# A change to a kernel

A Trainium2 kernel in raw Bass. Each change is traced through the code before it is run; then its result is given, and at the end why.

## The inputs

The reference program's inputs, by name, type and shape:

~~~text
L0_attn_x: float32 [4, 256, 256]
L0_attn_norm1_w: float32 [256]
L0_attn_left_W: float32 [256, 256]
L0_attn_left_b: float32 [256]
L0_attn_right_W: float32 [256, 256]
L0_attn_right_b: float32 [256]
L0_attn_conv_w: float32 [4, 256]
L0_attn_conv_b: float32 [256]
L0_attn_ga_W: float32 [256, 256]
L0_attn_ga_b: float32 [256]
L0_attn_gx_W: float32 [256, 256]
L0_attn_gx_b: float32 [256]
L0_attn_a_param: float32 [256]
L0_attn_out_W: float32 [256, 256]
L0_attn_out_b: float32 [256]
L0_attn_norm2_w: float32 [256]
L0_attn_up1_W: float32 [256, 768]
L0_attn_up1_b: float32 [768]
L0_attn_up2_W: float32 [256, 768]
L0_attn_up2_b: float32 [768]
L0_attn_down_W: float32 [768, 256]
L0_attn_down_b: float32 [256]
L0_ffn_gate_w: float32 [256, 8]
L0_ffn_w1: float32 [8, 256, 1024]
L0_ffn_b1: float32 [8, 1024]
L0_ffn_w2: float32 [8, 1024, 256]
L0_ffn_b2: float32 [8, 256]
L0_c: float32 [4, 256]
L0_wmod: float32 [256, 1536]
~~~

## The kernel

This version passes the check below. Parts that the changes do not touch are left out, as marked.

~~~python
from contextlib import ExitStack
import concourse.bass as bass
from concourse import mybir
ALU = mybir.AluOpType
ACT = mybir.ActivationFunctionType
F32 = mybir.dt.float32
F32R = mybir.dt.float32r
I32 = mybir.dt.int32
BF16 = mybir.dt.bfloat16
P = 128
HT = 512
CAP = 320
class Order:
    def __init__(self):
        self.filled, self.drained, self.at, self.next = [0] * 8, [0] * 8, {}, 0
    def take(self, key, drains=1, bank=None):
        b = self.next if bank is None else bank
        self.next = (b + 1) % 8
        self.filled[b] += 1
        self.at[key] = (b, self.filled[b], self.drained[b])
        self.drained[b] += drains
    def loop(self, key, bank):
        self.at[key] = (bank, self.filled[bank], self.drained[bank])
class Steps:
    def __init__(self, engine, sem):
        self.engine, self.sem, self.n = engine, sem, 0
    def mark(self, ins):
        ins.then_inc(self.sem, 1)
        self.n += 1
        return self.n
    def need(self, n):
        self.engine.wait_ge(self.sem, n)
    def link(self, ins):
        self.need(self.mark(ins))
def adaln_block(nc, I, out):
    B, S, D = I["L0_attn_x"].shape
    H = I["L0_attn_left_W"].shape[1]
    F = I["L0_attn_up1_W"].shape[1]
    _, E = I["L0_ffn_gate_w"].shape
    FE = I["L0_ffn_w1"].shape[2]
    T = B * S
    NH = T // HT
    TT = T // P
    TH = HT // P
    BH = HT // S
    KD, KH, KF, KE = D // P, H // P, F // P, FE // P
    TAPS = I["L0_attn_conv_w"].shape[0]
    PAD = TAPS - 1
# ... lines 49 to 57 left out
    order = Order()
    for key in ["cT", "mod_a", ("xh", 0, 0), ("xh", 0, 1), ("ms", 0), "vec", ("rb", 0), ("xh", 1, 0), ("xh", 1, 1)]:
        order.take(key, drains=2 if key[0] in ("xh", "rb") else 1)
# ... lines 61 to 71 left out
    def take_out(hf):
        for dt in range(KD):
            order.take(("out", hf, dt))
# ... lines 75 to 88 stand in the diff
    def take_down(hf):
# ... lines 90 to 118 left out
    take_up(1, 1)
    take_up(1, 2)
# ... lines 121 to 133 stand in the diff
    order.take(("busy", 1), drains=0)
    take_xh2(1)
    order.take(("logits", 1), drains=2)
# ... lines 137 to 145 left out
    with ctx:
        sem = lambda n: ctx.enter_context(nc.semaphore(n))
        bank = [ctx.enter_context(nc.psum_tensor(f"bank{b}", [P, HT], F32)) for b in range(8)]
        filled = [sem(f"bank_filled{b}") for b in range(8)]
        drained = [sem(f"bank_drained{b}") for b in range(8)]
        SA, CA, GA, SB, CB, GB = range(6)
        top = [(nc.sbuf_base + 31) // 32 * 32]
        def at(name, off, shape, dt=F32):
            return nc.alloc_sbuf_tensor_at(name, [P, *shape], dt, offset=off)
        def region(size):
            off = top[0]
            top[0] += (size + 31) // 32 * 32
            return off
        def new(name, shape, dt=F32):
            n = 4
            for s in shape:
                n *= s
            return at(name, region(n), shape, dt)
        ident = new("ident", [P])
        rows = new("rows", [P])
        rows_e = new("rows_e", [P])
        cols = new("cols", [NV])
        b1c = new("b1c", [E * KE])
        b1_now = new("b1_now", [KE])
        mod = new("mod", [2 * 5, B])
        gbb = new("gbb", [B, D])
        small = new("small", [64])
        c_row = new("c_row", [D])
        cT = new("cT", [KD, B])
# ... lines 175 to 182 left out
        before = new("before", [E, E])
        earlier, all_ones = new("earlier", [P], BF16), new("all_ones", [P], BF16)
# ... lines 185 to 194 stand in the diff
        o_xT = top[0]
        xT = new("xT", [KD, T])
# ... lines 197 to 204 left out
        raw_a = new("raw_a", [len(first), KD, D])
# ... lines 206 to 214 left out
        x_tok, x2_tok = at("x_tok", o_x, [TT, D]), at("x2_tok", o_x, [TT, D])
        o_r1 = region(2 * KF * T * 4)
        TB = KD * T * 4
# ... lines 218 to 228 left out
        wmod = at("wmod", o_r1 + 4 * TB, [KD, GB * D])
# ... lines 230 to 237 stand in the diff
        e1_hi, e1_lo = at("e1_hi", o_wm, [KD, FE], F32R), at("e1_lo", o_wm + EB, [KD, FE], F32R)
# ... lines 239 to 242 left out
        biases = at("biases", o_r1, [TT, D])
# ... lines 244 to 250 stand in the diff
            w1_hi.append(at(f"w1_hi{s}", o, [KD, FE], F32R))
            w1_lo.append(at(f"w1_lo{s}", o + EB, [KD, FE], F32R))
        for s, o in enumerate((o_n, o_wm + 2 * EB)):
# ... lines 254 to 266 stand in the diff
        xe_hi = [at(f"xe_hi{s}", o_c + 2 * s * CB4, [KD, CAP], F32R) for s in range(2)]
        xe_lo = [at(f"xe_lo{s}", o_c + (4 + 2 * s) * CB4, [KD, CAP], F32R) for s in range(2)]
        xe_tok = [at(f"xe_tok{s}", o_c + 8 * CB4 + s * ST * D * 4, [ST, D]) for s in range(2)]
        assert 12 * CB4 + 2 * ST * D * 4 <= 12 * HB and 2 * ST * D * 4 <= 4 * BH * (S + PAD) * 4
        y_tok = [at(f"y_tok{s}", o_rbuf + s * ST * D * 4, [ST, D]) for s in range(2)]
# ... lines 272 to 285 stand in the diff
        vec_in, c_in, ffn_in = sem("vec_in"), sem("c_in"), sem("ffn_in")
        wmod_in, wmod2_in, wmod3_in, vec2_in = sem("wmod_in"), sem("wmod2_in"), sem("wmod3_in"), sem("vec2_in")
        a_in = [sem(f"a_in_{n}") for n, _ in first]
        m_in = [sem(f"m_in_{n}") for n in second]
        wm_hi_done, wm_lo_done = sem("wm_hi_done"), sem("wm_lo_done")
        par_in, softplus_done = sem("par_in"), sem("softplus_done")
# ... lines 292 to 297 left out
        conv_done = sem("conv_done")
# ... lines 299 to 302 left out
        h2_hi, h2_lo = sem("h2_hi"), sem("h2_lo")
# ... lines 304 to 318 stand in the diff
        e2_hi_done, e2_lo_done = sem("e2_hi_done"), sem("e2_lo_done")
        eg_hi_done, eg_lo_done = sem("eg_hi_done"), sem("eg_lo_done")
        stored = sem("stored")
# ... lines 322 to 333 stand in the diff
            return engine.value_load(overflow[0:1, 0:1], min_val=0, max_val=1)
        def load_vectors(engine, some, done):
# ... lines 336 to 341 left out
        def _(sp):
# ... lines 343 to 361 left out
            def load_w1(e):
                sp.dma_start(e_raw1[:].rearrange("p (e k n) -> p e k n", e=1, k=KD), w1v[:, bass.ds(e, 1)]).then_inc(raw1_in, 16)
            def load_w2(e):
                sp.dma_start(e_raw2[:].rearrange("p (e k n) -> p e k n", e=1, k=KE), w2v[:, bass.ds(e, 1)]).then_inc(raw2_in, 16)
# ... lines 366 to 374 stand in the diff
            with sp.If(ov == 0):
                def rows_of(buf, e, room):
# ... lines 377 to 398 stand in the diff
                        sp.wait_ge(filled[b5], turned + e + 2)
                        load_x(e + 3)
                        sp.wait_ge(w1_lo_done, e + 3)
                        load_w1(e + 3)
# ... lines 403 to 414 stand in the diff
                    sp.wait_ge(b_scattered[hf], 16 * TH)
# ... lines 416 to 431 left out
        def _(pe):
            def begin(key):
                b, _, need = order.at[key]
                if need:
                    pe.wait_ge(drained[b], need)
                return b, bank[b]
            def end(ins, b):
                ins.then_inc(filled[b], 1)
            def until_drained(key, times=1):
                b, _, before_ = order.at[key]
                pe.wait_ge(drained[b], before_ + times)
            def transposes(key, src, n, rows_, step=P):
                b, ps = begin(key)
                for j in range(n):
                    ins = nc.tensor.transpose(ps[:, j * step:j * step + rows_], src(j), ident[0:rows_, 0:rows_])
                end(ins, b)
# ... lines 448 to 514 left out
            def stay_busy(key, w, n):
                b, ps = begin(key)
                for k in range(n):
                    ins = nc.tensor.matmul(ps[:], w[:, 0:P], w[:, 0:HT], start=True, stop=True)
                end(ins, b)
# ... lines 520 to 541 left out
            side("right", 0, 1)
# ... lines 543 to 564 stand in the diff
                pe.wait_ge(n_lo_done, KD * (hf + 1))
                product(("up1", hf, m), wm(0, KD)(m), split_of(n_hi, n_lo, hf), KD)
                product(("up2", hf, m), wm(1, KD)(m), split_of(n_hi, n_lo, hf), KD)
            def down(hf, dts=range(KD)):
                wm_ready(3)
                pe.wait_ge(v_hi_done, KF * (hf + 1))
                pe.wait_ge(v_lo_done, KF * (hf + 1))
                for dt in dts:
                    product(("down", hf, dt), wm(2, KF)(dt), split_of(v_hi, v_lo, hf), KF)
# ... lines 574 to 597 left out
            def places(hf):
                pe.wait_ge(consts2_done, 3)
                pe.wait_ge(sel_done, hf + 1)
                sel = sel_16
# ... lines 602 to 605 left out
                for t in range(t0 + TH - 1):
                    a = max(t + 1 - t0, 0)
                    n = TH + 1 - a
                    ins = nc.tensor.matmul(ps[:, a * E:(a + n) * E].rearrange("p (t e) -> p t e", e=E), all_ones[:],
# ... lines 610 to 616 stand in the diff
                end(ins, b)
            def second_biases(hf):
                until_drained(("cwT", hf))
# ... lines 620 to 638 left out
            up(1, 1)
            up(1, 2)
# ... lines 641 to 653 stand in the diff
            pe.wait_ge(w1_hi_done, 1)
            stay_busy(("busy", 1), w1_hi[0].rearrange("p k n -> p (k n)"), 6)
# ... lines 656 to 662 left out
            def all_experts():
                pe.wait_ge(h2_hi, NH * KD)
                pe.wait_ge(h2_lo, NH * KD)
                with pe.Fori(0, E) as e:
                    pe.wait_ge(e1_hi_done, e + 1)
                    pe.wait_ge(e1_lo_done, e + 1)
                    for n in range(NH * KE):
                        hf, f = n // KE, n % KE
                        b, _, need = order.at[("s1", n % 4)]
# ... lines 672 to 723 left out
            with pe.If(ov == 0):
                for j in range(2):
                    b, _, need = order.at[("rest", j)]
# ... lines 727 to 740 left out
        def _(act):
            def full(key):
                b, n, _ = order.at[key]
                act.wait_ge(filled[b], n)
                return b, bank[b]
            def until_drained(key, times=1):
                b, _, before_ = order.at[key]
# ... lines 748 to 760 stand in the diff
            def ln_root(n):
                hf = (n - 1) % NH
# ... lines 763 to 769 left out
            def mean_root(key, hf):
                b, ps = full(key)
                nc.scalar.activation(rms[:, hf, :], ps[:, 0:TH], ACT.Sqrt, bias=eps_rms, scale=1.0 / D).then_inc(drained[b], 1)
            def hi_of_n(hf, key):
                for dt in range(KD):
# ... lines 775 to 780 stand in the diff
            act.dma_start(b2_row[0:E, :], I["L0_ffn_b2"]).then_inc(ffn_in, 16)
# ... lines 782 to 831 left out
            for m in range(KH):
# ... lines 833 to 840 stand in the diff
                until_drained(("up2", n // KF, n % KF))
                nc.scalar.activation(v_hi[:, n % KF, hs[n // KF]], v_tile[n % 4], ACT.Copy).then_inc(v_hi_done, 1)
# ... lines 843 to 849 left out
            def keep_x2(hf):
                for p in range(2):
                    until_drained(("x2t", hf, p))
                    b, ps = full(("x2t", hf, p))
                    nc.scalar.activation(x2_tok[:, hf * TH + 2 * p:hf * TH + 2 * p + 2, :], ps[:].rearrange("p (q d) -> p q d", q=2),
                                         ACT.Copy).then_inc(drained[b], 1)
# ... lines 856 to 862 stand in the diff
                nc.scalar.activation(rt[:, 1, ts, :], rt[:, 0, ts, :], ACT.Exp).then_inc(exp_done, 1)
# ... lines 864 to 966 left out
        def _(dve):
            st = Steps(dve, dve_step)
            def full(key):
                b, n, _ = order.at[key]
                dve.wait_ge(filled[b], n)
                return b, bank[b]
            def until_drained(key, times=1):
                b, _, before_ = order.at[key]
                dve.wait_ge(drained[b], before_ + times)
            hs = [slice(h * HT, (h + 1) * HT) for h in range(NH)]
            nc.vector.memset(small[:, 0:1], 1.0).then_inc(consts_done, 1)
            nc.vector.memset(small[:, 1:2], 1e-5)
# ... lines 979 to 985 stand in the diff
# ... lines 986 to 991 left out
            def ln_apply(tile, dst, n, empties=None, first=0):
# ... lines 993 to 999 left out
# ... lines 1000 to 1009 stand in the diff
            ln_stats(x_tiles(0))
# ... lines 1011 to 1016 stand in the diff
                st.link(nc.vector.reciprocal(lru[:, 2, :], lru[:, 2, :]))
                st.link(nc.vector.tensor_tensor(lru[:, 2, :], lru[:, 2, :], lru[:, 1, :], ALU.mult))
# ... lines 1019 to 1050 left out
            def rms_apply(key, hf, src, w):
# ... lines 1052 to 1054 left out
                for dt in range(KD):
                    ins = nc.vector.scalar_tensor_tensor(out=xn[:, dt, hs[hf]], in0=hT[:, dt, hs[hf]], scalar=C(w, dt), in1=ps[:],
# ... lines 1057 to 1059 left out
            def rms_lo(key, hf, n):
                b, _, _ = order.at[key]
                for dt in range(KD):
                    dve.wait_ge(n_hi_done, KD * (n - 1) + dt + 1)
                    ins = nc.vector.tensor_tensor(n_lo[:, dt, hs[hf]], xn[:, dt, hs[hf]], n_hi[:, dt, hs[hf]].bitcast(F32), ALU.subtract)
# ... lines 1065 to 1073 left out
            def conv(n):
                hf, m = n // KH, n % KH
                until_drained(("right", hf, m), 2)
                for k in range(PAD):
                    ins = nc.vector.scalar_tensor_tensor(
# ... lines 1079 to 1096 left out
            def bounded(g, s1, s2):
                st.mark(nc.vector.tensor_scalar(s1, g, 0.0, 2.0, ALU.is_ge, ALU.mult))
                st.link(nc.vector.tensor_scalar(s2, g, -1.0, None, ALU.mult))
# ... lines 1100 to 1108 stand in the diff
                for k in range(hf * KH, (hf + 1) * KH):
                    until_drained(("gate", hf, k % KH, 1))
# ... lines 1111 to 1131 left out
            b, ps = full("mod_b")
# ... lines 1133 to 1138 stand in the diff
            st.need(inputs(1))
# ... lines 1140 to 1143 left out
            recur(2)
# ... lines 1145 to 1155 stand in the diff
                b, ps = full(("up2", hf, m))
                if n >= 4:
                    dve.wait_ge(v_lo_done, n - 3)
                nc.vector.scalar_tensor_tensor(out=v_tile[n % 4], in0=ps[:], scalar=C("up2_b", m), in1=g_tile[n % 4],
                                               op0=ALU.add, op1=ALU.mult).then_inc(drained[b], 1)
            def x2_of(hf):
                for dt in range(KD):
# ... lines 1163 to 1166 left out
                    for q in range(BH):
                        bb = hf * BH + q
                        xs = xT[:, dt, bb * S:(bb + 1) * S]
                        ins = nc.vector.scalar_tensor_tensor(out=xs, in0=tmp[:, 2 + dt, q * S:(q + 1) * S], scalar=M(GA, dt, bb), in1=xs,
# ... lines 1171 to 1191 left out
            big, high, both = small[:, 24:24 + TT], small[:, 40:40 + TT], small[:, 48:48 + TT]
            def across(v):
                return v.rearrange("p (t e) -> p t e", e=1).to_broadcast([P, TH, E])
            def choose(hf):
                ts = slice(hf * TH, (hf + 1) * TH)
# ... lines 1197 to 1210 left out
                sel = rt[:, 6, ts, :]
                nc.vector.tensor_scalar(sel_16[:, ts, :], rank, 2.0, None, ALU.is_lt).then_inc(sel_done, 1)
                st.link(nc.vector.tensor_scalar(sel, rank, 2.0, None, ALU.is_lt))
# ... lines 1214 to 1219 stand in the diff
                b, ps = full(("places", hf))
# ... lines 1221 to 1224 left out
                slot, sel = rt[:, 7, ts, :], rt[:, 6, ts, :]
# ... lines 1226 to 1228 left out
                until_drained(("places", hf))
                st.link(nc.vector.tensor_tensor(slot, slot, sel, ALU.mult))
                st.mark(nc.vector.tensor_reduce(high[:, ts], slot, mybir.AxisListType.X, ALU.max))
# ... lines 1232 to 1252 stand in the diff
                                        ALU.subtract).then_inc(w1_lo_done, 1)
# ... lines 1254 to 1257 left out
            for n in range(KF + 1):
# ... lines 1259 to 1263 left out
                if n == 3:
                    rms_apply(("rb2", 1), 1, ("out", 1), "norm2_w")
# ... lines 1266 to 1288 stand in the diff
            until_drained(("xr", 1, 0))
            until_drained(("xr", 1, 1))
# ... lines 1291 to 1297 left out
            for hf in range(NH):
                for k in range(2):
                    p = 2 * hf + k
# ... lines 1301 to 1323 stand in the diff
                        dve.wait_ge(xe_hi_done, e * KD + dt + 1)
                        nc.vector.tensor_tensor(xe_lo[e % 2][:, dt, :], bank[b][:, 0:CAP], xe_hi[e % 2][:, dt, :].bitcast(F32), ALU.subtract).then_inc(xe_lo_done, 1)
                def own_lo_of(e, f):
                    dve.wait_ge(own_hi_done, e * KE + f + 1)
                    nc.vector.tensor_tensor(own_lo[e % 2][:, f, :], own_raw[:, f % 4, :], own_hi[e % 2][:, f, :].bitcast(F32), ALU.subtract).then_inc(own_lo_done, 1)
# ... lines 1329 to 1338 stand in the diff
                    if e + 1 < E:
# ... lines 1340 to 1348 left out
                    if e + 1 < E:
# ... lines 1350 to 1361 stand in the diff
                for hf in range(NH):
# ... lines 1363 to 1365 left out
                with dve.Fori(0, E) as e:
# ... lines 1367 to 1372 left out
                    for t8 in range(TT):
                        b, base, before_ = order.at[("rest", t8 % 4)]
# ... lines 1375 to 1384 left out
        def _(pool):
# ... lines 1386 to 1394 left out
            nc.gpsimd.affine_select(out=earlier[:], in_=earlier[:], compare_op=ALU.is_gt, fill=0.0, base=0,
                                    pattern=[[1, P]], channel_multiplier=-1).then_inc(consts2_done, 1)
            nc.gpsimd.memset(before[:], 1.0).then_inc(pool_step, 1)
# ... lines 1398 to 1419 stand in the diff
                pool.wait_ge(slots_done, 2 * hf + 2)
# ... lines 1421 to 1438 stand in the diff
                with pool.Fori(0, E) as e:
                    pool.wait_ge(e1_hi_done, e + 1)
                    lo(e1_lo[:], e_raw1[:].rearrange("p (k n) -> p k n", k=KD), e1_hi[:], e1_lo_done)
# ... lines 1442 to 1447 stand in the diff
    from concourse.bass_utils import run_bass_kernel_spmd
    nc = bacc.Bacc("TRN2", target_bir_lowering=False, num_devices=1)
    arrays, aps = {}, {}
    for name, a in inputs.items():
# ... lines 1452 to 1457 stand in the diff
~~~

## The check

Each version is built for the chip and then run in the instruction-level simulator with its race detector on. The run must end, and the outputs must be finite and agree with the reference within bounds. A version can fail by a data race, a semaphore race, a deadlock, NaN or inf, wrong values, a read of memory that it has not written, or a refusal by the build. The simulator fills memory that was never written with NaN and refuses most reads of bytes that still belong to an earlier tile.

## Change 1, to the kernel above

~~~diff
--- before.py
+++ after.py
@@ -75,14 +75,12 @@
     take_gates(0)
     take_side("right", 1)
     take_side("left", 1)
-    order.take("mod_b")
+    for key in ["mod_b", "gb", "b1"]:
+        order.take(key)
     take_gates(1)
-    order.take(("busy", 3), drains=0)
     take_out(0)
     order.take(("ms2", 0))
     order.take(("rb2", 0), drains=2)
-    for key in [("gb", 0), ("gb", 1), "b1"]:
-        order.take(key)
     def take_up(hf, m):
         order.take(("up1", hf, m))
         order.take(("up2", hf, m))
@@ -121,13 +119,13 @@
     take_x2t(0)
     take_up(1, 3)
     take_up(1, 4)
+    take_up(1, 5)
     take_xh2(0)
-    take_up(1, 5)
+    order.take(("down", 1, 0))
     order.take(("logits", 0), drains=2)
     take_h2t(0)
-    order.take(("down", 1, 0))
+    order.take(("down", 1, 1))
     order.take(("places", 0))
-    order.take(("down", 1, 1))
     order.take(("cwT", 0))
     take_x2t(1)
     take_biases(0)
@@ -185,10 +183,10 @@
         sel_16 = new("sel_16", [TT, E], BF16)
         slot_base = new("slot_base", [E])
         overflow = new("overflow", [1], I32)
-        unused_slots = new("unused_slots", [E])
         slot_a, slot_b = new("slot_a", [TT], I32), new("slot_b", [TT], I32)
-        row_a, row_b = new("row_a", [TT], I32), new("row_b", [TT], I32)
-        w_a, w_b = new("w_a", [TT]), new("w_b", [TT])
+        EXTRA = E + 2
+        DX = D + EXTRA
+        blank = new("blank", [(CAP + P - 1) // P, EXTRA])
         lru = new("lru", [8, KH])
         a_col = new("a_col", [KH])
         rt = new("rt", [9, TT, E])
@@ -230,8 +228,8 @@
         wmod_gb = at("wmod_gb", o_xT, [KD, D])
         bound_tmp = at("bound_tmp", o_t + 10 * HB, [2, D])
         xhat = at("xhat", o_t + 6 * HB, [TT, D])
-        o_rbuf = top[0]
-        rbuf = new("rbuf", [4, BH, S + PAD])
+        o_rbuf = region(max(4 * BH * (S + PAD), TT * DX) * 4)
+        rbuf = at("rbuf", o_rbuf, [4, BH, S + PAD])
         e_raw1 = at("e_raw1", o_raw, [EPACK])
         e_raw2 = at("e_raw2", o_raw + EB, [EPACK])
         assert 4 * EB <= 6 * NM * 4 and 2 * EB <= 3 * NM * 4
@@ -244,7 +242,7 @@
         g_hi = at("g_hi", o_r1, [KE, T], F32R)
         g_lo = at("g_lo", o_r1 + KE * T * 4, [KE, T], F32R)
         g_raw = at("g_raw", o_r1 + 2 * KE * T * 4, [4, HT])
-        acc = at("acc", o_rbuf, [TT, D])
+        acc = at("acc", o_xT, [TT, D])
         assert 2 * KE * T * 4 + 4 * HB <= 2 * KF * T * 4 + 12 * HB
         w1_hi, w1_lo, w2_hi, w2_lo = [], [], [], []
         for s, o in enumerate((o_wa, o_wm)):
@@ -254,13 +252,15 @@
             w2_hi.append(at(f"w2_hi{s}", o, [KE, D], F32R))
             w2_lo.append(at(f"w2_lo{s}", o + EB, [KE, D], F32R))
         assert 2 * EB <= 2 * NA * 4 and 4 * EB <= 6 * NM * 4 and 2 * EB <= 2 * TB
-        h2_tok = at("h2_tok", o_xT, [2, NH, 2, D])
+        h2_rows = at("h2_rows", o_rbuf, [TT, DX])
         CB4 = CAP * 4
         own_hi = [at(f"own_hi{s}", o_r1 + 2 * s * KE * CB4, [KE, CAP], F32R) for s in range(2)]
         own_lo = [at(f"own_lo{s}", o_r1 + (2 * s + 1) * KE * CB4, [KE, CAP], F32R) for s in range(2)]
-        y_a, y_b = at("y_a", o_r1 + 4 * KE * CB4, [TT, D]), at("y_b", o_xT + TB, [TT, D])
-        assert 4 * KE * CB4 + TT * D * 4 <= 2 * KF * T * 4
         ST = (CAP + P - 1) // P
+        o_g = o_r1 + 4 * KE * CB4
+        gb_rows = [at(f"gb_rows{s}", o_g + s * ST * D * 4, [ST, D]) for s in range(2)]
+        meta = at("meta", o_g + 2 * ST * D * 4, [E, ST, EXTRA])
+        assert 4 * KE * CB4 + 2 * ST * D * 4 + E * ST * EXTRA * 4 <= 2 * KF * T * 4
         LAST = CAP - (ST - 1) * P
         own_raw = at("own_raw", o_t, [4, CAP])
         o_c = o_t + 4 * CB4
@@ -272,14 +272,13 @@
         assert top[0] <= nc.sbuf_usable_end, (top[0], nc.sbuf_usable_end)
         ones = small[:, 0:1]
         eps_ln, eps_rms = small[:, 1:2], small[:, 2:3]
-        def h2_tile(t):
-            return h2_tok[:, t // 2 % 2, t // TH, t % 2, :]
         def C(name, k=0):
             return cols[:, row[name] + k:row[name] + k + 1]
         def M(which, dt, b):
             return mod[:, 2 * which + dt, b:b + 1]
         x_view = I["L0_attn_x"].rearrange("b s d -> (b s) d").rearrange("(t p) d -> p t d", p=P)
-        out_view = out.rearrange("b s d -> (b s) d").rearrange("(t p) d -> p t d", p=P)
+        out_rows = out.rearrange("b s d -> (b s) d")
+        out_view = out_rows[0:T].rearrange("(t p) d -> p t d", p=P)
         def packed(w):
             return w.rearrange("(k p) n -> p k n", p=P)
         x_in = [sem(f"x_in{h}") for h in range(NH)]
@@ -304,15 +303,16 @@
         top_done, exp_done = sem("top_done"), sem("exp_done")
         consts2_done, sel_done = sem("consts2_done"), sem("sel_done")
         overflow_done, slots_done = sem("overflow_done"), sem("slots_done")
-        rest_done, rows_done = sem("rest_done"), sem("rows_done")
+        rest_done = sem("rest_done")
+        marks_done, blank_done, blank_in = sem("marks_done"), sem("blank_done"), sem("blank_in")
+        table_in, base_in, spare_in = sem("table_in"), sem("base_in"), sem("spare_in")
+        meta_in, gb_in = [sem(f"meta_in{e}") for e in range(E)], [sem(f"gb_in{s}") for s in range(2)]
         rows_filled = sem("rows_filled")
         a_scattered, b_scattered = [sem(f"a_scattered{h}") for h in range(NH)], [sem(f"b_scattered{h}") for h in range(NH)]
         xe_in = [sem(f"xe_in{s}") for s in range(2)]
         xe_hi_done, xe_lo_done = sem("xe_hi_done"), sem("xe_lo_done")
         own_hi_done, own_lo_done = sem("own_hi_done"), sem("own_lo_done")
-        y_out = [sem(f"y_out{s}") for s in range(2)]
-        a_gathered = [sem(f"a_gathered{t}") for t in range(TT)]
-        b_gathered = [sem(f"b_gathered{t}") for t in range(TT)]
+        y_added = [sem(f"y_added{s}") for s in range(2)]
         w1_hi_done, w1_lo_done, w2_hi_done, w2_lo_done = sem("w1_hi_done"), sem("w1_lo_done"), sem("w2_hi_done"), sem("w2_lo_done")
         raw1_in, raw2_in = sem("raw1_in"), sem("raw2_in")
         e1_hi_done, e1_lo_done = sem("e1_hi_done"), sem("e1_lo_done")
@@ -322,12 +322,12 @@
         dve_step, pool_step = sem("dve_step"), sem("pool_step")
         acc_done = sem("acc_done")
         g_free, acc_turn = sem("g_free"), sem("acc_turn")
-        bias_done = sem("bias_done")
+        bias_done, gb_bounded, gbb_in = sem("bias_done"), sem("gb_bounded"), sem("gbb_in")
         abs_done, x2_half = sem("abs_done"), sem("x2_half")
         def three(m, n):
             return ((m[0], n[0]), (m[0], n[1]), (m[1], n[0]))
-        x_rows = nc.dram_tensor("x_rows", (E * T, D), F32, kind="Internal").ap()
-        y_rows = nc.dram_tensor("y_rows", (E * CAP, D), F32, kind="Internal").ap()
+        x_rows = nc.dram_tensor("x_rows", (E * T, DX), F32, kind="Internal").ap()
+        gb_table = nc.dram_tensor("gb_table", (B, D), F32, kind="Internal").ap()
         whole = (ST - 1) * P
         def overflowed(engine):
             engine.wait_ge(overflow_done, 1)
@@ -366,9 +366,22 @@
             load_w1(0)
             load_w2(0)
             xr = I["L0_attn_x"].rearrange("b s d -> (b s) d")
-            sp.dma_start(x_rows.rearrange("(e c) d -> e c d", c=T)[:, 0:CAP],
+            by_expert = x_rows.rearrange("(e c) d -> e c d", c=T)
+            sp.dma_start(by_expert[:, 0:CAP, 0:D],
                          xr[0:CAP].rearrange("(e c) d -> e c d", e=1).to_broadcast([E, CAP, D])).then_inc(rows_filled, 16)
+            sp.dma_start(out_rows[T:T + CAP], xr[0:CAP]).then_inc(spare_in, 16)
+            sp.wait_ge(blank_done, 2)
+            for k in range(ST):
+                n = P if k < ST - 1 else LAST
+                sp.dma_start(by_expert[:, k * P:k * P + n, D:DX].rearrange("e p d -> p e d"),
+                             blank[0:n, k:k + 1, :].to_broadcast([n, E, EXTRA])).then_inc(blank_in, 16)
             sp.wait_ge(rows_filled, 16)
+            sp.wait_ge(blank_in, 16 * ST)
+            sp.wait_ge(gb_bounded, 1)
+            sp.dma_start(gb_table, c_row[0:B, :]).then_inc(table_in, 16)
+            sp.wait_ge(table_in, 16)
+            sp.dma_start(gbb[:].rearrange("p b d -> p (b d)"),
+                         gb_table.rearrange("(o b) d -> o (b d)", o=1).to_broadcast([P, B * D])).then_inc(gbb_in, 16)
             sp.wait_ge(w1_lo_done, 1)
             load_w1(1)
             ov = overflowed(sp)
@@ -377,22 +390,20 @@
                     r = buf[e * room:e * room + CAP]
                     return r[0:whole].rearrange("(k p) d -> p k d", p=P), r[whole:CAP].rearrange("(c o) d -> c o d", o=1)
                 def load_x(e):
-                    a, b = rows_of(x_rows, e, T)
+                    a, b = rows_of(x_rows[:, 0:D], e, T)
                     sp.dma_start(xe_tok[e % 2][:, 0:ST - 1, :], a).then_inc(xe_in[e % 2], 16)
                     sp.dma_start(xe_tok[e % 2][0:LAST, ST - 1:ST, :], b).then_inc(xe_in[e % 2], 16)
-                def store_y(e):
-                    for j, per in ((2, 2), (3, 1)):
-                        b, _, before_ = order.at[("rest", j)]
-                        sp.wait_ge(drained[b], before_ + (e + 1) * per)
-                    a, b = rows_of(y_rows, e, CAP)
-                    sp.dma_start(a, y_tok[e % 2][:, 0:ST - 1, :]).then_inc(y_out[e % 2], 16)
-                    sp.dma_start(b, y_tok[e % 2][0:LAST, ST - 1:ST, :]).then_inc(y_out[e % 2], 16)
+                    a, b = rows_of(x_rows[:, D:DX], e, T)
+                    sp.dma_start(meta[:, e, 0:ST - 1, :], a).then_inc(meta_in[e], 16)
+                    sp.dma_start(meta[0:LAST, e, ST - 1:ST, :], b).then_inc(meta_in[e], 16)
                 for hf in range(NH):
                     sp.wait_ge(a_scattered[hf], 16 * TH)
                 load_x(0)
                 for hf in range(NH):
                     sp.wait_ge(b_scattered[hf], 16 * TH)
                 load_x(1)
+                sp.wait_ge(rest_done, TT // 2)
+                sp.dma_start(out_view, x2_tok[:]).then_inc(base_in, 16)
                 b5, turned, _ = order.at[("rest", 1)]
                 for e in range(-1, E):
                     if e + 3 < E:
@@ -403,12 +414,8 @@
                     if e + 2 < E:
                         sp.wait_ge(w2_lo_done, e + 2)
                         load_w2(e + 2)
-                    if e >= 0:
-                        store_y(e)
-                for p in range(TT // 2):
-                    sp.wait_ge(acc_done, 2 * (p + 1))
-                    sp.dma_start(out_view[:, 2 * p:2 * p + 2, :], y_b[:, 2 * p:2 * p + 2, :]).then_inc(stored, 16)
-                sp.wait_ge(stored, 16 * (TT // 2))
+                for s in range(2):
+                    sp.wait_ge(y_added[s], 16 * ST * (E // 2))
             with sp.Else():
                 for hf in range(NH):
                     sp.wait_ge(a_scattered[hf], 16 * TH)
@@ -543,22 +550,18 @@
             side("left", 1, 1)
             pe.wait_ge(wmod2_in, 16)
             modulation("mod_b", range(2 * GA, 2 * GB))
+            pe.wait_ge(wmod3_in, 16)
+            b, ps = begin("gb")
+            for k in range(KD):
+                ins = nc.tensor.matmul(ps[0:B, 0:D], cT[:, k, :], wmod_gb[:, k, :], start=(k == 0), stop=(k == KD - 1))
+            end(ins, b)
+            pe.wait_ge(ffn_in, 16 * 3)
+            transposes("b1", lambda j: rows_e[0:E * KE, :], 1, E * KE)
             gates(1)
             pe.wait_ge(a_in[4], 16)
-            stay_busy(("busy", 3), raw_a[:, 0].rearrange("p k n -> p (k n)"), 3)
             out_products(0)
             mean_square2(0)
             spread2(0)
-            pe.wait_ge(wmod3_in, 16)
-            for g in range(2):
-                b, ps = begin(("gb", g))
-                for bb in range(2):
-                    for k in range(KD):
-                        ins = nc.tensor.matmul(ps[:, bb * D:(bb + 1) * D], cT[:, k, 2 * g + bb:2 * g + bb + 1].to_broadcast([P, P]),
-                                               wmod_gb[:, k, :], start=(k == 0), stop=(k == KD - 1))
-                end(ins, b)
-            pe.wait_ge(ffn_in, 16 * 3)
-            transposes("b1", lambda j: rows_e[0:E * KE, :], 1, E * KE)
             wm_ready(2)
             def up(hf, m):
                 pe.wait_ge(n_hi_done, KD * (hf + 1))
@@ -610,7 +613,7 @@
                                            sel[:, t:t + 1, :].to_broadcast([P, n, E]), start=False, stop=(t == t0 + TH - 2))
                 end(ins, b)
             def turn_weights(hf):
-                pe.wait_ge(top_done, hf + 1)
+                pe.wait_ge(top_done, 2 * hf + 2)
                 b, ps = begin(("cwT", hf))
                 for j in range(TH):
                     ins = nc.tensor.transpose(ps[0:E, j * P:(j + 1) * P], rt[:, 5, hf * TH + j, :], ident[:])
@@ -641,13 +644,13 @@
             x2_to_tokens(0)
             up(1, 3)
             up(1, 4)
+            up(1, 5)
             xhat2_blocks(0)
-            up(1, 5)
+            down(1, [0])
             logits(0)
             to_tokens("h2t", 0, hT)
-            down(1, [0])
+            down(1, [1])
             places(0)
-            down(1, [1])
             turn_weights(0)
             x2_to_tokens(1)
             second_biases(0)
@@ -748,13 +751,12 @@
                 act.wait_ge(drained[b], before_ + times)
             hs = [slice(h * HT, (h + 1) * HT) for h in range(NH)]
             act.dma_start(c_row[0:B, :], I["L0_c"]).then_inc(c_in, 16)
-            act.dma_start(a_col[:].rearrange("p (k o) -> p k o", o=1), I["L0_attn_a_param"].rearrange("(k p o) -> p k o", p=P, o=1), allow_slow_non_contiguous=True).then_inc(par_in, 16)
             act.dma_start(wmod[:, :, 0:2 * D], packed(I["L0_wmod"])[:, :, 0:2 * D]).then_inc(wmod_in, 16)
+            act.dma_start(a_col[:].rearrange("p (k o) -> p k o", o=1), I["L0_attn_a_param"].rearrange("(k p o) -> p k o", p=P, o=1),
+                          allow_slow_non_contiguous=True).then_inc(par_in, 16)
             act.wait_ge(consts_done, 2)
             act.wait_ge(c_in, 16)
             nc.scalar.activation(c_sig[0:B, :], c_row[0:B, :], ACT.Sigmoid).then_inc(sigmoid_done, 1)
-            act.wait_ge(abs_done, 1)
-            nc.scalar.activation(lru[:, 1, :], lru[:, 1, :], ACT.Sigmoid).then_inc(abs_done, 1)
             def m_hi(n):
                 act.wait_ge(m_in[n], 16)
                 nc.scalar.activation(wm_hi[:, n], raw_m[:, n], ACT.Copy).then_inc(wm_hi_done, 1)
@@ -775,6 +777,8 @@
                     until_drained(key, dt + 1)
                     nc.scalar.activation(n_hi[:, dt, hs[hf]], xn[:, dt, hs[hf]], ACT.Copy).then_inc(n_hi_done, 1)
             ln_root(1)
+            act.wait_ge(abs_done, 1)
+            nc.scalar.activation(lru[:, 1, :], lru[:, 1, :], ACT.Sigmoid).then_inc(abs_done, 1)
             load_vectors(act, names[0::2], vec_in)
             act.dma_start(rows_e[0:E * KE, :], I["L0_ffn_b1"].rearrange("e (k p) -> (e k) p", p=P)).then_inc(ffn_in, 16)
             act.dma_start(gate_w[:], packed(I["L0_ffn_gate_w"])).then_inc(ffn_in, 16)
@@ -833,8 +837,8 @@
                 gate_functions(1, m)
             decays(1)
             squares(0, "out", 1)
+            mean_root(("ms2", 0), 0)
             roots(1)
-            mean_root(("ms2", 0), 0)
             hi_of_n(0, ("rb2", 0))
             act.wait_ge(y_done, KH)
             def v_hi_of(n):
@@ -856,7 +860,7 @@
             def keep_h2(hf):
                 for p in range(2):
                     b, ps = full(("h2t", hf, p))
-                    nc.scalar.activation(h2_tok[:, p, hf, :, :], ps[:].rearrange("p (q d) -> p q d", q=2), ACT.Copy).then_inc(drained[b], 1)
+                    nc.scalar.activation(h2_rows[:, hf * TH + 2 * p:hf * TH + 2 * p + 2, 0:D], ps[:].rearrange("p (q d) -> p q d", q=2), ACT.Copy).then_inc(drained[b], 1)
             def numerators(hf):
                 ts = slice(hf * TH, (hf + 1) * TH)
                 until_drained(("logits", hf), 2)
@@ -979,7 +983,6 @@
             nc.vector.memset(small[:, 2:3], 1e-8).then_inc(consts_done, 1)
             pads = st.mark(nc.vector.memset(rbuf[:, :, :, 0:PAD], 0.0))
             for e in range(E):
-                st.mark(nc.vector.memset(unused_slots[:, e:e + 1], float(e * (T - CAP))))
                 slot_base_ready = st.mark(nc.vector.memset(slot_base[:, e:e + 1], float(e * T + 1)))
             dve.sem_inc(g_free, 4)
             def ln_stats(tile):
@@ -1000,10 +1003,6 @@
                 return last
             def x_tiles(hf):
                 return [(j, x_tok[:, j, :]) for j in range(hf * TH, (hf + 1) * TH)]
-            a_par = a_col[:]
-            dve.wait_ge(par_in, 16)
-            st.link(nc.vector.tensor_scalar(lru[:, 1, :], a_par, -1.0, None, ALU.mult))
-            nc.vector.tensor_tensor(lru[:, 1, :], lru[:, 1, :], a_par, ALU.min).then_inc(abs_done, 1)
             dve.wait_ge(sigmoid_done, 1)
             nc.vector.tensor_tensor(c_row[0:B, :], c_row[0:B, :], c_sig[0:B, :], ALU.mult).then_inc(silu_done, 1)
             dve.wait_ge(x_in[0], 16)
@@ -1011,6 +1010,10 @@
             b, ps = full("cT")
             nc.vector.tensor_copy(cT[:], ps[:, 0:KD * B].rearrange("p (k b) -> p k b", k=KD)).then_inc(drained[b], 1)
             ln_apply(x_tiles(0), xhat, 1).then_inc(xhat_done, 1)
+            a_par = a_col[:]
+            dve.wait_ge(par_in, 16)
+            st.link(nc.vector.tensor_scalar(lru[:, 1, :], a_par, -1.0, None, ALU.mult))
+            nc.vector.tensor_tensor(lru[:, 1, :], lru[:, 1, :], a_par, ALU.min).then_inc(abs_done, 1)
             def softplus():
                 dve.wait_ge(abs_done, 2)
                 st.link(nc.vector.tensor_scalar(lru[:, 2, :], lru[:, 1, :], -1.0, 2.0, ALU.mult, ALU.add))
@@ -1100,9 +1103,6 @@
                 st.link(nc.vector.tensor_tensor(s2, s2, g, ALU.max))
                 st.link(nc.vector.tensor_scalar(s2, s2, 0.25, None, ALU.max))
                 st.link(nc.vector.scalar_tensor_tensor(out=g, in0=s1, scalar=-1.0, in1=s2, op0=ALU.add, op1=ALU.mult))
-            def bounded_rows(g):
-                until_drained(("gb", g // 2))
-                bounded(gbb[:, g, :], bound_tmp[:, 0, :], bound_tmp[:, 1, :])
             def u_of(k):
                 return ui[:, k % KH, hs[k // KH]]
             def inputs(hf):
@@ -1133,6 +1133,10 @@
             nc.vector.tensor_copy(mod[:, 2 * GA:2 * GB, :], ps[:, 2 * GA * B:2 * GB * B].rearrange("p (j b) -> p j b", b=B)).then_inc(drained[b], 1)
             until_drained("mod_b")
             st.mark(nc.vector.tensor_scalar(mod[:, 2 * CB:2 * CB + 2, :], mod[:, 2 * CB:2 * CB + 2, :], 1.0, None, ALU.add))
+            b, ps = full("gb")
+            nc.vector.tensor_copy(c_row[0:B, :], ps[0:B, 0:D]).then_inc(drained[b], 1)
+            b, ps = full("b1")
+            nc.vector.tensor_copy(b1c[:], ps[:, 0:E * KE]).then_inc(drained[b], 1)
             st.need(ready)
             recur(0)
             recur(1)
@@ -1145,11 +1149,8 @@
             recur(3)
             bounded(mod[:, 2 * GA:2 * GA + 2, :], small[:, 8:16].rearrange("p (k b) -> p k b", k=2),
                     small[:, 16:24].rearrange("p (k b) -> p k b", k=2))
-            for g in range(2):
-                b, ps = full(("gb", g))
-                nc.vector.tensor_copy(gbb[:, 2 * g:2 * g + 2, :], ps[:].rearrange("p (b d) -> p b d", b=2)).then_inc(drained[b], 1)
-            b, ps = full("b1")
-            nc.vector.tensor_copy(b1c[:], ps[:, 0:E * KE]).then_inc(drained[b], 1)
+            bounded(c_row[0:B, :], bound_tmp[0:B, 0, :], bound_tmp[0:B, 1, :])
+            dve.sem_inc(gb_bounded, 1)
             def v_of(n):
                 hf, m = n // KF, n % KF
                 until_drained(("up1", hf, m))
@@ -1214,6 +1215,7 @@
                 st.link(nc.vector.tensor_tensor(rt[:, 3, ts, :], sel, pe_, ALU.mult))
                 st.link(nc.vector.tensor_reduce(big[:, ts], rt[:, 3, ts, :], mybir.AxisListType.X, ALU.add))
                 st.link(nc.vector.reciprocal(big[:, ts], big[:, ts]))
+                nc.vector.tensor_tensor(h2_rows[:, ts, D:D + E], rt[:, 3, ts, :], across(big[:, ts]), ALU.mult).then_inc(top_done, 1)
                 nc.vector.tensor_tensor(rt[:, 5, ts, :], rt[:, 3, ts, :], across(big[:, ts]), ALU.mult).then_inc(top_done, 1)
             def slots(hf):
                 ts = slice(hf * TH, (hf + 1) * TH)
@@ -1232,21 +1234,6 @@
                 st.link(nc.vector.tensor_reduce(both[:, ts], slot, mybir.AxisListType.X, ALU.add))
                 nc.vector.scalar_tensor_tensor(out=slot_a[:, ts], in0=both[:, ts], scalar=-1.0, in1=high[:, ts], op0=ALU.add, op1=ALU.subtract).then_inc(slots_done, 1)
                 nc.vector.tensor_scalar(slot_b[:, ts], high[:, ts], -1.0, None, ALU.add).then_inc(slots_done, 1)
-            def two_results():
-                slot, sel, here = rt[:, 7, :, :], rt[:, 6, :, :], rt[:, 8, :, :]
-                wide = lambda v: v.rearrange("p (t e) -> p t e", e=1).to_broadcast([P, TT, E])
-                dve.wait_ge(top_done, NH)
-                dve.wait_ge(slots_done, 2 * NH)
-                for w, is_it in ((w_b, ALU.is_equal), (w_a, ALU.is_lt)):
-                    st.link(nc.vector.tensor_tensor(here, slot, wide(high), is_it))
-                    st.link(nc.vector.tensor_tensor(here, here, rt[:, 5, :, :], ALU.mult))
-                    st.link(nc.vector.tensor_reduce(w[:], here, mybir.AxisListType.X, ALU.add))
-                st.link(nc.vector.tensor_tensor(here, slot, unused_slots[:].rearrange("p (t e) -> p t e", t=1).to_broadcast([P, TT, E]), ALU.subtract))
-                st.link(nc.vector.tensor_tensor(here, here, sel, ALU.mult))
-                st.mark(nc.vector.tensor_reduce(high, here, mybir.AxisListType.X, ALU.max))
-                st.link(nc.vector.tensor_reduce(both, here, mybir.AxisListType.X, ALU.add))
-                nc.vector.scalar_tensor_tensor(out=row_a[:], in0=both, scalar=-1.0, in1=high, op0=ALU.add, op1=ALU.subtract).then_inc(rows_done, 1)
-                nc.vector.tensor_scalar(row_b[:], high, -1.0, None, ALU.add).then_inc(rows_done, 1)
             def w1_lo_of(e):
                 dve.wait_ge(w1_hi_done, e + 1)
                 nc.vector.tensor_tensor(w1_lo[e % 2][:], e_raw1[:].rearrange("p (k n) -> p k n", k=KD), w1_hi[e % 2][:].bitcast(F32),
@@ -1266,23 +1253,18 @@
                     m_lo(2)
                 if n == 4:
                     rms_lo(("rb2", 1), 1, 2)
-                if n == 5:
-                    bounded_rows(0)
             until_drained(("xr", 0, 0))
             until_drained(("xr", 0, 1))
             x2_of(0)
             v_of(KF + 1)
             w1_lo_of(0)
-            bounded_rows(1)
             v_of(KF + 2)
-            bounded_rows(2)
             ln_stats(x2_tiles(0))
             v_of(KF + 3)
             second_norm(0)
             v_of(KF + 4)
+            v_of(KF + 5)
             modulate("xh2", 0, CB, SB)
-            v_of(KF + 5)
-            bounded_rows(3)
             centre(0)
             choose(0)
             slots(0)
@@ -1301,23 +1283,17 @@
                     until_drained(("b2", hf, k))
                     until_drained(("h2t", hf, k))
                     until_drained(("x2t", hf, 1), 2)
+                    if p == 0:
+                        dve.wait_ge(gbb_in, 16)
                     g = gbb[:, 2 * p * P // S:2 * p * P // S + 1, :].to_broadcast([P, 2, D])
                     bits = biases[:, 2 * p:2 * p + 2, :]
-                    st.link(nc.vector.tensor_tensor(bits, bits, h2_tok[:, k, hf, :, :], ALU.add))
+                    st.link(nc.vector.tensor_tensor(bits, bits, h2_rows[:, 2 * p:2 * p + 2, 0:D], ALU.add))
                     st.link(nc.vector.tensor_tensor(bits, bits, g, ALU.mult))
                     nc.vector.tensor_tensor(x2_tok[:, 2 * p:2 * p + 2, :], x2_tok[:, 2 * p:2 * p + 2, :], bits, ALU.add).then_inc(rest_done, 1)
-            two_results()
             dve.wait_ge(rest_done, TT // 2)
             at_branch = st.n
             ov = overflowed(dve)
             with dve.If(ov == 0):
-                def times_gb(y, w, gathered, t):
-                    dve.wait_ge(gathered[t], 16)
-                    st.link(nc.vector.scalar_tensor_tensor(out=y[:, t, :], in0=y[:, t, :], scalar=w[:, t:t + 1],
-                                                           in1=gbb[:, t * P // S, :], op0=ALU.mult, op1=ALU.mult))
-                def add_a(t):
-                    times_gb(y_a, w_a, a_gathered, t)
-                    return st.mark(nc.vector.tensor_tensor(x2_tok[:, t, :], x2_tok[:, t, :], y_a[:, t, :], ALU.add))
                 def x_lo(e):
                     for dt in range(KD):
                         b, base, _ = order.at[("rest", dt)]
@@ -1329,10 +1305,14 @@
                 def keep_y(e, k):
                     n = P if k < ST - 1 else LAST
                     b, base, _ = order.at[("rest", 2 + k % 2)]
-                    if e >= 2 and k == 0:
-                        dve.wait_ge(y_out[e % 2], 32 * (e // 2))
+                    if k == 0:
+                        if e >= 2:
+                            dve.wait_ge(y_added[e % 2], 16 * ST * (e // 2))
+                        dve.wait_ge(meta_in[e], 32)
+                        dve.wait_ge(gb_in[e % 2], 16 * ST * (e // 2 + 1))
                     dve.wait_ge(filled[b], e * (1 if k % 2 else 2) + base + k // 2 + 1)
-                    nc.vector.tensor_copy(y_tok[e % 2][0:n, k, :], bank[b][0:n, 0:D]).then_inc(drained[b], 1)
+                    nc.vector.scalar_tensor_tensor(out=y_tok[e % 2][0:n, k, :], in0=bank[b][0:n, 0:D], scalar=meta[0:n, e, k, e:e + 1],
+                                                   in1=gb_rows[e % 2][0:n, k, :], op0=ALU.mult, op1=ALU.mult).then_inc(drained[b], 1)
                 x_lo(0)
                 w1_lo_of(1)
                 for e in range(-1, E):
@@ -1350,12 +1330,6 @@
                         w2_lo_of(e + 1)
                     if e >= 0:
                         keep_y(e, 2)
-                for t in range(TT):
-                    a_added = add_a(t)
-                st.need(a_added)
-                for t in range(TT):
-                    times_gb(y_b, w_b, b_gathered, t)
-                    nc.vector.tensor_tensor(y_b[:, t, :], x2_tok[:, t, :], y_b[:, t, :], ALU.add).then_inc(acc_done, 1)
             with dve.Else():
                 st.n = at_branch
                 nc.vector.memset(acc[:], 0.0).then_inc(acc_turn, 1)
@@ -1398,22 +1372,28 @@
             pool.wait_ge(pool_step, 1)
             nc.gpsimd.affine_select(out=before[:], in_=before[:], compare_op=ALU.is_gt, fill=0.0, base=0,
                                     pattern=[[1, E], [-1, E]], channel_multiplier=0).then_inc(ident_done, 1)
+            nc.gpsimd.memset(blank[:], 0.0).then_inc(blank_done, 1)
+            pool.wait_ge(blank_done, 1)
+            nc.gpsimd.iota(blank[:].bitcast(I32)[:, :, E:E + 1], [[P, ST], [1, 1]], base=T, channel_multiplier=1).then_inc(blank_done, 1)
             def until_drained(key, times=1):
                 b, _, before_ = order.at[key]
                 pool.wait_ge(drained[b], before_ + times)
             def lo(dst, whole, hi, done):
                 nc.gpsimd.tensor_tensor(dst, whole, hi.bitcast(F32), ALU.subtract).then_inc(done, 1)
+            pool.wait_ge(conv_done, NH * KH)
+            marks = h2_rows[:].bitcast(I32)
+            nc.gpsimd.iota(marks[:, :, D + E:D + E + 1], [[P, TT], [1, 1]], base=0, channel_multiplier=1).then_inc(marks_done, 1)
+            nc.gpsimd.iota(marks[:, :, D + E + 1:DX], [[1, TT // (S // P)], [0, S // P]], base=0, channel_multiplier=0).then_inc(marks_done, 1)
             for n in range(NH * KF):
                 hf, m = n // KF, n % KF
                 pool.wait_ge(v_hi_done, n + 1)
                 lo(v_lo[:, m, hs[hf]], v_tile[n % 4], v_hi[:, m, hs[hf]], v_lo_done)
             def scatter(t, slots_, done):
-                nc.gpsimd.indirect_dma_start(x_rows, bass.IndirectOffsetOnAxis(ap=slots_[:, t:t + 1], axis=0), h2_tile(t), None).then_inc(done, 16)
-            def gather(t, y, rows_, slots_, done):
-                nc.gpsimd.indirect_dma_start(y[:, t, :], None, rows_, bass.IndirectOffsetOnAxis(ap=slots_[:, t:t + 1], axis=0)).then_inc(done, 16)
+                nc.gpsimd.indirect_dma_start(x_rows, bass.IndirectOffsetOnAxis(ap=slots_[:, t:t + 1], axis=0), h2_rows[:, t, :], None).then_inc(done, 16)
             def to_experts(hf):
                 for p in range(2):
                     until_drained(("h2t", hf, p))
+                pool.wait_ge(top_done, 2 * hf + 1)
                 pool.wait_ge(slots_done, 2 * hf + 1)
                 for j in range(TH):
                     scatter(hf * TH + j, slot_a, a_scattered[hf])
@@ -1421,18 +1401,40 @@
                 for j in range(TH):
                     scatter(hf * TH + j, slot_b, b_scattered[hf])
             pool.wait_ge(rows_filled, 16)
+            pool.wait_ge(blank_in, 16 * ST)
+            pool.wait_ge(marks_done, 2)
             to_experts(0)
             to_experts(1)
+            pool.wait_ge(table_in, 16)
+            pool.wait_ge(spare_in, 16)
             ov = overflowed(pool)
             with pool.If(ov == 0):
-                pool.wait_ge(y_out[0], 32 * (E // 2))
-                pool.wait_ge(y_out[1], 32 * (E // 2 - 1))
-                pool.wait_ge(rows_done, 2)
-                for t in range(TT):
-                    gather(t, y_a, y_rows[0:(E - 1) * CAP], row_a, a_gathered[t])
-                pool.wait_ge(y_out[1], 32 * (E // 2))
-                for t in range(TT):
-                    gather(t, y_b, y_rows, row_b, b_gathered[t])
+                spans = [(k, P if k < ST - 1 else LAST) for k in range(ST)]
+                ids = meta[:].bitcast(I32)
+                def gather_gb(e):
+                    pool.wait_ge(meta_in[e], 32)
+                    if e >= 2:
+                        for j, per in ((2, 2), (3, 1)):
+                            b, _, before_ = order.at[("rest", j)]
+                            pool.wait_ge(drained[b], before_ + (e - 1) * per)
+                    for k, n in spans:
+                        nc.gpsimd.indirect_dma_start(gb_rows[e % 2][0:n, k, :], None, gb_table,
+                                                     bass.IndirectOffsetOnAxis(ap=ids[0:n, e, k, E + 1:EXTRA], axis=0)).then_inc(gb_in[e % 2], 16)
+                def add_y(e):
+                    if e >= 1:
+                        pool.wait_ge(y_added[(e - 1) % 2], 16 * ST * ((e - 1) // 2 + 1))
+                    for k, n in spans:
+                        b, _, before_ = order.at[("rest", 2 + k % 2)]
+                        pool.wait_ge(drained[b], before_ + e * (1 if k % 2 else 2) + k // 2 + 1)
+                        nc.gpsimd.indirect_dma_start(out_rows, bass.IndirectOffsetOnAxis(ap=ids[0:n, e, k, E:E + 1], axis=0),
+                                                     y_tok[e % 2][0:n, k, :], None, compute_op=ALU.add).then_inc(y_added[e % 2], 16)
+                gather_gb(0)
+                gather_gb(1)
+                pool.wait_ge(base_in, 16)
+                for e in range(E):
+                    add_y(e)
+                    if e + 2 < E:
+                        gather_gb(e + 2)
             with pool.Else():
                 b, n, _ = order.at[("busy", 2)]
                 pool.wait_ge(filled[b], n)
@@ -1442,6 +1444,7 @@
                     pool.wait_ge(e2_hi_done, e + 1)
                     lo(e2_lo[:], e_raw2[:].rearrange("p (k n) -> p k n", k=KE), e2_hi[:], e2_lo_done)
 _OUT_SHAPE = (4, 256, 256)
+_ROOM_SHAPE = (6, 256, 256)
 def kernel(**inputs):
     import numpy as np
     import concourse.bacc as bacc
@@ -1452,6 +1455,6 @@
         a = np.ascontiguousarray(a)
         arrays[f"in_{name}"] = a
         aps[name] = nc.dram_tensor(f"in_{name}", a.shape, mybir.dt.from_np(a.dtype), kind="ExternalInput").ap()
-    out = nc.dram_tensor("out_x", _OUT_SHAPE, F32, kind="ExternalOutput").ap()
+    out = nc.dram_tensor("out_x", _ROOM_SHAPE, F32, kind="ExternalOutput").ap()
     adaln_block(nc, aps, out)
-    return run_bass_kernel_spmd(nc, [arrays], core_ids=[0]).results[0]["out_x"]
+    return run_bass_kernel_spmd(nc, [arrays], core_ids=[0]).results[0]["out_x"][0:_OUT_SHAPE[0]]
~~~

### Trace

1. Hunks in order.
 - Bank order: `"gb"` and `"b1"` are taken beside `mod_b`; `("busy", 3)` and the two old gb keys go; `up(1,5)`, `xh2(0)`, `down(1,·)`, `places` are permuted.
 - SBUF: `unused_slots`, `row_*`, `w_*` go; `blank` arrives; `o_rbuf` becomes a region under `rbuf` and `h2_rows`; `acc` moves to `o_xT`; `gb_rows` and `meta` sit at `o_g`.
 - Semaphores: gather and `y_out` ones go; `y_added`, `meta_in`, `gb_in`, `blank_*`, `table_in`, `base_in`, `spare_in`, `marks_done` and others come.
 - DRAM: `x_rows` is DX wide, `gb_table` is new, `out` has 6*256 rows.
 - SP: fills blanks and spare rows, broadcasts `gbb`, loads meta, stores the base.
 - PE: new gb matmul; `turn_weights` waits `2 * hf + 2`.
 - ACT: `a_col` load, lru sigmoid and `mean_root` move; `keep_h2` writes `h2_rows`.
 - DVE: gb copy and bounding, weights into `h2_rows`, weighted `keep_y`; `two_results` removed.
 - Pool: iotas, wide scatters, gb gathers, accumulating scatters to `out_rows`.

2. Bank order against PE order. `take`: mod_b, gb, b1, gates(1), out(0), ms2, rb2. PE issues modulation, gb, b1, gates(1), out, ms2, spread2, the same order. Later both have up(1,5), xh2(0), down(1,0), logits(0), h2t, down(1,1), places(0), cwT(0). DVE runs `v_of(KF + 5)` before `modulate("xh2", 0, ...)`, matching. Could a gate that follows gb in PE's order wait on a DVE that waits for that gate? DVE drains gb and b1 right after mod_b, before `st.need(ready)` and `recur(0)`; on DVE half 1's gates are first needed by `inputs(1)`, later. The 20 or so unprinted lines before mod_b already preceded its drain. No cycle is seen.

3. ACT order. ACT now waits `abs_done` 1 after `ln_root(1)`. DVE supplies it after `ln_apply(x_tiles(0), xhat, 1)`, which needs only that root. `par_in` was issued at ACT's start. The later ACT DMAs supply `ffn_in` 48, issued before any gate work, so PE's earlier wait is met. `wmod3_in`'s issuer is not printed. `mean_root(("ms2", 0), 0)` before `roots(1)` needs out_products(0) and squares of half 0; squares already stood before `roots(1)`, and PE's spread follows the mean square. It closes.

4. gb values. `cT[:, k, :]` is [128, 4], the output `ps[0:B, 0:D]` is one row per batch, and two k steps accumulate. DVE copies to `c_row`, whose PE reader finished before `cT` was drained. `bounded(c_row[0:B, :], bound_tmp...)` ends with `st.link`, then `dve.sem_inc(gb_bounded, 1)`: the wait in link makes completion precede the increment. `bound_tmp` lies at `o_t + 10 * HB`; xhat spans 6 to 10 HB, so it is clear. Whether any `tmp` user at 10 HB is still live after `recur(3)` stands in left-out lines. SP stores `gb_table`, waits 16, broadcasts to `gbb`; DVE waits `gbb_in`, Pool waits `table_in`. A DMA reading what another wrote waits for the full count, as the Trainium skill's DMA page requires.

5. `h2_rows` under `rbuf`. With S=256, BH=2: rbuf is 4*2*259*4 = 8288 bytes; with E=8, DX=266: 8*266*4 = 8512. Growth is small. Pool's iotas wait `conv_done` NH*KH, all conv reads. ACT writes columns 0:D much later, downstream of conv through PE. DVE writes D:D+8 in `choose`. Columns 264 and 265 are the iotas. All 266 have a writer. Scatter waits h2t drained, `top_done` 2hf+1, `slots_done`, `marks_done` 2. The two top_done writers are both on the FIFO DVE: the weight write is count 1 then 3, rt[5] is 2 then 4; `turn_weights` waits 2, 4. Correct.

6. Iotas. `[[P, TT], [1, 1]]` base 0 gives token 128t+p. `[[1, 4], [0, 2]]` gives 0,0,1,1,2,2,3,3, which is t//2, the batch. Its dims 4x2 face an output of 8x1; element counts agree, and the Trainium skill does not say whether shapes must match. `blank` memset is waited before its iota; column 8 holds 1024+128k+p, column 9 the integer 0, weights 0.

7. Blank fill. k=0,1 cover 128 rows, k=2 covers 64, CAP=320 in all; `blank_in` reaches 48. Pool waits rows_filled 16 and blank_in 48 before scattering over them, so real rows overwrite placeholders.

8. Meta and gb_rows. own_hi/lo take 4*KE*CB4 from `o_r1`, so `o_g` lies beyond them. Does meta's load overwrite `v_hi`/`v_lo` that PE still reads? Its issue follows `a_scattered[1]`, thus slots(1), logits(1), thus PE's down(1,1). Each `meta_in[e]` gets two DMAs, 32, and nothing else. `gather_gb(2)` waits bank-6 drained +2 and bank-7 +1, expert 0's three `keep_y`; gb_in[0] goes 48 then 96, never shared by two generations in flight. For e=7: (7-1)*2 and 6*1, expert 5 done, slot 1. Correct.

9. `y_tok` now overlaps `h2_rows` tiles, which b scatters read. `keep_y(0,0)` waits `meta_in[0]`, issued after the a scatters only. Is it behind `b_scattered`? SP issues `load_x(1)` after both b waits. The DVE loop runs from -1 with the `e + 1` work before the final `keep_y(e, 2)`, and `own_lo_of(1, ·)` needs expert 1's turned tokens, from `xe_in[1]`. The exact place of `keep_y(e, 0)` is left out; the double-buffered `own_lo[e % 2]` fits up(1) before down(0), but the printed lines do not prove it.

10. Accumulate. The skill warns that an accumulating DMA beside another access of the same bytes loses updates, and that indices must be unique within one DMA. One expert's 320 rows carry distinct tokens plus 1024+slot placeholders: unique across its three DMAs. `add_y(e)` waits `y_added[(e-1)%2]` at 48*((e-1)//2+1): e=1 gives 48, e=4 waits slot 1 at 96, e=7 waits slot 0 at 192. Base and spare writes are waited via `base_in`, `spare_in`. Top index 1343 is below 1536. Accumulate is issued from GpSimd, the engine the skill requires. Spare rows receive finite*0.

11. `keep_y`: in0 PSUM, in1 SBUF, scalar SBUF, all starting at partition 0, legal with one PSUM input. For e=2 it waits y_added[0] 48. Pool's add_y(0) waits bank 6 at +1, bank 7 at +1, bank 6 at +2, matching k=0,1,2. Pool waits only on earlier DVE work, so no cycle. SP's end wait is 48*4 = 192 per slot, exactly the total.

12. Else branch. `acc` at `o_xT` is 8192 bytes, equal to xT. DVE has waited for both x2t halves, so PE's reads of xT are over. Semaphore total: about 20 new against 19 removed.

13. No printed line gives a fault. The riskiest access is `y_tok` over `h2_rows`; `load_x(1)` behind `sp.wait_ge(b_scattered[hf], 16 * TH)` appears to order it through expert 1's work. Next come `bound_tmp`'s earlier use and the iota shape. The forecast is a pass, with a data race as the main alternative.

Verdict before the run: it passes the check (chance of passing: 73 in 100).

### Result

The version passed the check. It also gave the right result on a Trainium2 chip.

## Why change 1 passed

A near version deadlocked:

~~~text
DeadlockException: Deadlock detected!
simulate(): machine quiescent with 39 timeline(s) still parked — deadlock:
  core 0 I-191: parked on SemWait { wait: SyncWait { sync_type: semaphore, id: 182, ant_name: Some("a_scattered0"), wait_mode: sem_ge_imm, wait_value: Some(64), wait_reg: None }, receive_overhead_ns: 0 }
  core 0 I-2746: parked on SemWait { wait: SyncWait { sync_type: semaphore, id: 104, ant_name: Some("bank_filled4"), wait_mode: sem_ge_imm, wait_value: Some(13), wait_reg: None }, receive_overhead_ns: 8 }
[cut]
~~~

From that version to this one:

~~~diff
--- before.py
+++ after.py
@@ -1381,4 +1381,8 @@
             def lo(dst, whole, hi, done):
                 nc.gpsimd.tensor_tensor(dst, whole, hi.bitcast(F32), ALU.subtract).then_inc(done, 1)
+            pool.wait_ge(conv_done, NH * KH)
+            marks = h2_rows[:].bitcast(I32)
+            nc.gpsimd.iota(marks[:, :, D + E:D + E + 1], [[P, TT], [1, 1]], base=0, channel_multiplier=1).then_inc(marks_done, 1)
+            nc.gpsimd.iota(marks[:, :, D + E + 1:DX], [[1, TT // (S // P)], [0, S // P]], base=0, channel_multiplier=0).then_inc(marks_done, 1)
             for n in range(NH * KF):
                 hf, m = n // KF, n % KF
~~~

The place that could break most easily is the two mark columns of `h2_rows`. ACT writes `0:D` and DVE writes `D:D + E`; the last two columns come only from the Pool iotas. Pool scatters only after `pool.wait_ge(marks_done, 2)`.

By the code's own rule, a wait holds for ever if its increments are absent. The near version lacks the wait on `conv_done`, `marks` and both iotas, each carrying `.then_inc(marks_done, 1)`. Those are the only printed increments of `marks_done`, so it stays at 0 and `to_experts(0)` never starts. The message fits: I-191 is parked on `a_scattered0` at 64, which is `16 * TH` with TH 4, as in `sp.wait_ge(a_scattered[hf], 16 * TH)`. I-2746, parked on `bank_filled4` at 13, is likely downstream; the message does not name its engine.

Here both iotas stand before the wait on the same Pool stream and give exactly 2. They also write over `rbuf`, so `pool.wait_ge(conv_done, NH * KH)` keeps them behind the convolution. A version with the iotas but without that wait was not run. The later sums into `out_rows` are kept apart by the `y_added` wait before each next expert, the completion wait the DMA page asks for before another accumulate on the same bytes.

The trace in hindsight. The forecast was right. Step 5 decided it: it names a writer for every column of `h2_rows`, the `conv_done` wait, and `marks_done` 2 before the scatters. It did not ask what happens if the iotas are missing.

Step 11 is false in "Pool waits only on earlier DVE work": the branch also waits `meta_in[e]` at 32 and `base_in` at 16, raised by SP's DMAs, and `y_added`, raised by Pool's own.

The pass settles, for the simulator, the 4x2 iota pattern against an 8x1 output (step 6), the `y_tok` overlap (step 9) and the earlier use of `bound_tmp` (step 4). Steps 4 and 9 rested partly on left-out lines. The chip run gave the right result, which does not prove those orders on every schedule.

To carry over. When a row buffer gains extra columns that another engine fills, find the writer of each column and count the increments behind the wait that guards the scatter; if the buffer overlays an older one, check that the new writer waits for the old readers.
